# A change to a kernel

A Trainium2 kernel in Tile for eight cores. Each change is traced through the code before it is run; then its result is given, and at the end why.

## The inputs

From the reference program:

~~~python
kernel_name = 'mk_recurrent_d1_jaxref_r4_9cc255'
~~~

The reference program's inputs, by name, type and shape, before any split over the cores:

~~~text
L0_attn_u: bfloat16 [8, 1024, 256]
L0_attn_D: bfloat16 [256]
L0_attn_Lambda_re: bfloat16 [64]
L0_attn_Lambda_im: bfloat16 [64]
L0_attn_log_dt: bfloat16 [256]
L0_attn_W_re: bfloat16 [256, 64]
L0_attn_W_im: bfloat16 [256, 64]
L0_ffn_w_gate: bfloat16 [704, 256]
L0_ffn_w_up: bfloat16 [704, 256]
L0_ffn_w_down: bfloat16 [256, 704]
~~~

## The kernel

This version passes the check below.

~~~python
import numpy as np
import ml_dtypes
import concourse.bass as bass
from concourse import mybir
from concourse.libnrt import PhysicalAddress
from concourse.replica_groups import get_dma_mask_from_physical, logical_to_physical_core_id
AF = mybir.ActivationFunctionType
OP = mybir.AluOpType
AX = mybir.AxisListType
BF = mybir.dt.bfloat16
F32 = mybir.dt.float32
F16 = mybir.dt.float16
I16 = mybir.dt.int16
N_CORES = 8
GROUPS = [list(range(N_CORES))]
SHARD = ("core_a", "core_b", "hbm")
L, H, I, NS, LK = 1024, 256, 704, 64, 128
HC = H // N_CORES
IC = I // N_CORES
MAGIC = 1.5 * 2.0**32
FP_ONE = 2.0**14
def input_shard_spec():
    return {
        "L0_attn_u": (SHARD, None, None),
        "L0_attn_D": (SHARD,),
        "L0_attn_log_dt": (SHARD,),
        "L0_attn_W_re": (SHARD, None),
        "L0_attn_W_im": (SHARD, None),
        "L0_ffn_w_gate": (SHARD, None),
        "L0_ffn_w_up": (SHARD, None),
        "L0_ffn_w_down": (SHARD, None),
    }
def _constants():
    ident = np.concatenate([np.eye(128), np.eye(128)[::-1]], axis=1).astype(ml_dtypes.bfloat16)
    mul = np.concatenate([np.arange(16), 16 * np.arange(8), 16 * np.arange(8)])
    ph = np.array([[0.25] * 24 + [0.5] * 8, [0.0] * 16 + [0.5] * 8 + [0.75] * 8])
    kr = np.zeros((3 * HC + 2, HC, 32))
    for i in range(3):
        kr[HC * i + np.arange(HC), np.arange(HC)] = mul
    kr[3 * HC], kr[3 * HC + 1] = ph[0], ph[1]
    halves = np.zeros((2, 2, 128))
    halves[0, 0, :64], halves[1, 0, 64:] = 1.0, 1.0
    bf = ml_dtypes.bfloat16
    return ident, kr.reshape(3 * HC + 2, -1).astype(bf), halves.reshape(2, -1).astype(bf)
def kernel(tc, ins, outs):
    nc = tc.nc
    V, S, T, G = nc.vector, nc.scalar, nc.tensor, nc.gpsimd
    out = outs[0]
    ident_np, kr_np, halves_np = _constants()
    ident_d = nc.inline_tensor(ident_np, name="cident")
    kr_d = nc.inline_tensor(kr_np, name="ckr")
    halves_d = nc.inline_tensor(halves_np, name="chalves")
    groups = [(0, 2), (2, 2), (4, 2), (6, 1), (7, 1)]
    NG = len(groups)
    with (
        tc.sbuf_pool(name="keep", bufs=1) as keep,
        tc.sbuf_pool(name="work", bufs=2) as work,
        tc.psum_pool(name="ps", bufs=2) as ps,
        tc.tile_pool(name="dram", bufs=1, space=bass.MemoryType.DRAM) as dram,
    ):
        wgu_all = keep.tile([128, 4, 8, IC], BF, name="wgu_all")
        wd_all = keep.tile([128, 6, 8, HC], BF, name="wd_all")
        xa = keep.tile([128, 8, 8, HC], BF, name="xa")
        s_all = keep.tile([128, 8, 8, HC], BF, name="s_all")
        every = [keep.tile([128, 8, n * H], BF, name=f"every{g}") for g, (_, n) in enumerate(groups)]
        kp = dram.tile([HC, 384], BF, name="kp")
        idj = keep.tile([128, 256], BF, name="idj")
        kr = keep.tile([3 * HC + 2, HC * 32], BF, name="kr")
        kl = keep.tile([3 * HC + 2, 2, 128], BF, name="kl")
        x = keep.tile([128, 8, H], BF, name="x")
        wgu = keep.tile([IC, 2, H], BF, name="wgu")
        wd = keep.tile([2 * HC, 352], BF, name="wd")
        wri = keep.tile([HC, 2, 2, NS], BF, name="wri")
        ldt = keep.tile([3 * HC, 1], BF, name="ldt")
        lam = keep.tile([3 * HC, 2, 2, NS], BF, name="lam")
        dd = keep.tile([1, HC], BF, name="dd")
        S.preload_act_table_set("natural_log_exp_and_others")
        nc.sync.dma_start(out=wgu[:, 0, :], in_=ins["L0_ffn_w_gate"][:, :])
        nc.sync.dma_start(out=wgu[:, 1, :], in_=ins["L0_ffn_w_up"][:, :])
        xin = ins["L0_attn_u"][0].rearrange("(j p) c -> p j c", p=128)
        S.dma_start(out=x[:, 0:4, :], in_=xin[:, 0:4, :])
        S.dma_start(out=x[:, 4:8, :], in_=xin[:, 4:8, :])
        nc.sync.dma_start(out=idj[:], in_=ident_d[:, :])
        ident, flip = idj[:, 0:128], idj[:, 128:256]
        nc.sync.dma_start(out=wd[:, :], in_=ins["L0_ffn_w_down"][:, :].rearrange("r (h k) -> (r h) k", h=2))
        nc.sync.dma_start(out=kr[:], in_=kr_d[:, :])
        for i in range(3):
            G.dma_start(out=ldt[HC * i : HC * i + HC, :], in_=ins["L0_attn_log_dt"][:].unsqueeze(1))
        for i, nm in enumerate(("L0_attn_Lambda_re", "L0_attn_Lambda_im")):
            src = ins[nm][:].unsqueeze(0).unsqueeze(0).to_broadcast([3 * HC, 2, NS])
            S.dma_start(out=lam[:, i], in_=src)
        G.dma_start(out=kl[3 * HC :].rearrange("p a b -> p (a b)"), in_=halves_d[:, :])
        for d in range(2):
            G.dma_start(out=wri[:, 0, d, :], in_=ins["L0_attn_W_re"][:, :])
            G.dma_start(out=wri[:, 1, d, :], in_=ins["L0_attn_W_im"][:, :])
        G.dma_start(out=dd[:, :], in_=ins["L0_attn_D"][:].unsqueeze(0))
        m23 = 1.5 * 2.0**23
        m23c = keep.tile([128, 1], F32, name="m23c")
        V.memset(m23c[:], m23)
        zero = keep.tile([HC, 128], BF, name="zero")
        V.memset(zero[:], 0.0)
        e0 = keep.tile([1, 8], BF, name="e0")
        V.memset(e0[:], 0.0)
        V.memset(e0[:, 0:1], 1.0)
        dpad = keep.tile([1, HC, 16], BF, name="dpad")
        V.memset(dpad[:], 0.0)
        wdT = keep.tile([128, 3, 2, HC], BF, name="wdT")
        V.memset(wdT[:], 0.0)
        hq = [keep.tile([128, 2, 736], BF, name=f"hq{i}") for i in range(2)]
        for i in range(2):
            V.memset(hq[i][:, :, I:736], 0.0)
        for t in (0, 2):
            nc.sync.dma_start(out=kp[:, 128 * t : 128 * t + 128], in_=zero[:])
        pat = "p (b k e) -> p b k e"
        with tc.collective(
            replica_groups=GROUPS,
            shared_outs=[wgu_all[:], wd_all[:], xa[:], s_all[:]] + [e[:] for e in every],
            sems=4 + NG,
        ) as cc:
            def codes(src, p, n, tag, dsts):
                nb = n // 16
                am = work.tile([128, nb], F32, name=f"am{tag}")
                sc = work.tile([128, nb, 2], BF, name=f"sc{tag}")
                r1 = work.tile([128, nb], F32, name=f"r1{tag}")
                rs = work.tile([128, nb, 2], BF, name=f"rs{tag}")
                t16 = work.tile([128, n], F16, name=f"t16{tag}")
                V.tensor_reduce(
                    am[:p], src.rearrange("p (b j) -> p b j", j=16), axis=AX.X, op=OP.max,
                    apply_absolute_value=True,
                )
                yield
                V.tensor_scalar(
                    sc[:p], am[:p].unsqueeze(2).to_broadcast([p, nb, 2]),
                    FP_ONE / 6.0, FP_ONE * 1e-12, OP.mult, OP.max,
                )
                yield
                V.reciprocal(r1[:p], sc[:p, :, 0])
                yield
                V.tensor_copy(rs[:p], r1[:p].unsqueeze(2).to_broadcast([p, nb, 2]))
                yield
                V.tensor_tensor(
                    t16[:p].rearrange(pat, k=8, e=2), src.rearrange(pat, k=8, e=2),
                    rs[:p].unsqueeze(2).to_broadcast([p, nb, 8, 2]), OP.mult,
                )
                yield
                ti = t16[:p].bitcast(I16)
                V.tensor_scalar(ti, ti, MAGIC, MAGIC, OP.add, OP.subtract)
                yield
                m = n // len(dsts)
                for i, dst in enumerate(dsts):
                    V.tensor_tensor(
                        dst.rearrange(pat, k=8, e=2),
                        t16[:p, i * m : (i + 1) * m].rearrange(pat, k=8, e=2),
                        sc[:p, i * m // 16 : (i + 1) * m // 16].unsqueeze(2).to_broadcast(
                            [p, m // 16, 8, 2]
                        ),
                        OP.mult,
                    )
                    yield
            def weave(steps, fill):
                fill = list(fill)
                for _ in steps:
                    if fill:
                        fill.pop(0)()
                for f in fill:
                    f()
            wguq = keep.tile([IC, 2 * H], BF, name="wguq")
            wguT = keep.tile([128, 4, IC], BF, name="wguT")
            wdq = keep.tile([2 * HC, 352], BF, name="wdq")
            st = keep.tile([128, 8, 6], F32, name="st")
            ag = keep.tile([128, 8, 2], F32, name="ag")
            rstd = keep.tile([128, 8], F32, name="rstd")
            nmr = keep.tile([128, 8], F32, name="nmr")
            xn = keep.tile([128, 8, H], BF, name="xn")
            xs = keep.tile([128, 8, 8, HC], BF, name="xs")
            xq = keep.tile([128, 8, H], BF, name="xq")
            xqT = keep.tile([128, 2, 8, 128], BF, name="xqT")
            dt = keep.tile([3 * HC, 1], F32, name="dt")
            kv = keep.tile([3 * HC, 2, 128], F32, name="kv")
            kres = keep.tile([3 * HC, 2, 128], F32, name="kres")
            mag = keep.tile([128, 2, 512], F16, name="mag")
            rnd = keep.tile([128, 2, 512], F32, name="rnd")
            rr = keep.tile([128, 2, 512], F32, name="rr")
            sn = keep.tile([128, 2, 512], F16, name="sn")
            z = keep.tile([128, HC, 32], BF, name="z")
            v12 = keep.tile([128, HC, 2, 8], BF, name="v12")
            vv = keep.tile([128, HC, 8], BF, name="vv")
            taps = keep.tile([8, HC, 16], BF, name="taps")
            toep = keep.tile([128, HC, 256], BF, name="toep")
            sa = keep.tile([128, 8, 8, HC], BF, name="sa")
            def stat(j):
                return lambda: V.bn_stats(st[:, j, :], x[:, j, :])
            def aggr(q):
                def f():
                    for j in range(4 * q, 4 * q + 4):
                        V.bn_aggr(ag[:, j, :], st[:, j, :])
                return f
            def ln_scale(q):
                jq = slice(4 * q, 4 * q + 4)
                def f():
                    V.tensor_scalar(rstd[:, jq], ag[:, jq, 1], 1e-5, None, OP.add)
                    S.activation(rstd[:, jq], rstd[:, jq], AF.Ln)
                    S.activation(rstd[:, jq], rstd[:, jq], AF.Exp, scale=-0.5)
                return f
            def ln_shift(q):
                jq = slice(4 * q, 4 * q + 4)
                return lambda: V.scalar_tensor_tensor(
                    nmr[:, jq], ag[:, jq, 0], -1.0, rstd[:, jq], OP.mult, OP.mult
                )
            def norm_dve(j):
                V.tensor_scalar(
                    xn[:, j, :], x[:, j, :], ag[:, j, 0:1], rstd[:, j : j + 1], OP.subtract, OP.mult
                )
            def norm_act(j):
                S.activation(
                    xn[:, j, :], x[:, j, :], AF.Identity,
                    bias=nmr[:, j : j + 1], scale=rstd[:, j : j + 1],
                )
            def x_codes(g):
                gj = slice(4 * g, 4 * g + 4)
                return codes(
                    xn[:, gj, :].rearrange("p a b -> p (a b)"), 128, 4 * H, "x",
                    [xq[:, gj, :].rearrange("p a b -> p (a b)")],
                )
            def x_transpose(g):
                px = ps.tile([128, 2, 4, 128], BF, name="tp")
                for j in range(4):
                    for kt in range(2):
                        T.transpose(
                            px[:, kt, j, :], xq[:, 4 * g + j, 128 * kt : 128 * kt + 128], ident
                        )
                return lambda: S.copy(xqT[:, :, 4 * g : 4 * g + 4, :], px[:])
            def x_flip(q):
                pr = ps.tile([128, 2, 512], F32, name="big")
                for i in range(2):
                    j = 4 * q + 2 * i
                    T.matmul(
                        pr[:, i, :], lhsT=flip, rhs=xn[:, j : j + 2, :].rearrange("p a b -> p (a b)"),
                        start=True, stop=True,
                    )
                S.copy(
                    xs[:, :, 4 * q : 4 * q + 4, :].rearrange("p s j c -> p j s c"),
                    pr[:].rearrange("p a b -> p (a b)").rearrange("p (j s c) -> p j s c", j=4, s=8),
                )
            hs, pos, gts, gtu, obs = {}, {}, {}, {}, {}
            def stage_a(g, t):
                j0, n = groups[g]
                for half, name in ((0, "sg"), (1, "up")):
                    pg = ps.tile([128, 2, 512], F32, name="big")
                    pgf = pg[:].rearrange("p a b -> p (a b)")
                    for kt in range(2):
                        wv = wgu_all[:, 2 * kt + half].rearrange("p r m -> p (r m)")
                        for c0, c1 in ((0, 512), (512, I)):
                            T.matmul(
                                pgf[:, c0:c1], lhsT=xqT[:, kt, j0 + t, :], rhs=wv[:, c0:c1],
                                start=kt == 0, stop=kt == 1,
                            )
                    dst = work.tile([128, I], BF, name=name)
                    if half == 0:
                        S.activation(dst[:], pgf[:, 0:I], AF.Silu)
                        gts[g, t] = dst
                    else:
                        S.copy(dst[:], pgf[:, 0:I])
                        gtu[g, t] = dst
            def hprod(g, t):
                def f():
                    if g not in hs:
                        hs[g] = keep.tile([128, groups[g][1], I], BF, name=f"hh{g}")
                    V.tensor_tensor(hs[g][:, t, :], gts[g, t][:], gtu[g, t][:], OP.mult)
                return f
            def stage_b(g):
                n = groups[g][1]
                return codes(
                    hs[g][:].rearrange("p a b -> p (a b)")[:, 0 : n * I], 128, n * I, f"h{n}",
                    [hq[g % 2][:, t, 0:I] for t in range(n)],
                )
            def stage_c(g):
                n = groups[g][1]
                po = pos[g] = ps.tile([128, 2, H], F32, name="ob")
                hTs = []
                for t in range(n):
                    ph = ps.tile([128, 6, 128], BF, name="tp")
                    for c in range(6):
                        k0 = 352 * (c % 2) + 128 * (c // 2)
                        T.transpose(ph[:, c, :], hq[g % 2][:, t, k0 : k0 + 128], ident)
                    hT = work.tile([128, 6, 128], BF, name="hT")
                    S.copy(hT[:], ph[:])
                    hTs.append(hT)
                for t in range(n):
                    for c in range(6):
                        T.matmul(
                            po[:, t, :], lhsT=hTs[t][:, c, :],
                            rhs=wd_all[:, c].rearrange("p r m -> p (r m)"),
                            start=c == 0, stop=c == 5,
                        )
                gs = pos[g] = keep.tile([128, n, H], BF, name=f"gs{g}")
                S.activation(gs[:], po[:, 0:n], AF.Silu)
            def stage_d(g):
                j0, n = groups[g]
                gs = pos[g]
                ob = keep.tile([128, n, H], BF, name=f"ob{g}")
                gv = gs[:].rearrange("p j (r c) -> p j r c", r=8)
                def mul():
                    V.tensor_tensor(
                        gv, gv, s_all[:, :, j0 : j0 + n, :].rearrange("p r j c -> p j r c"), OP.mult
                    )
                def add():
                    V.tensor_tensor(ob[:], gs[:], x[:, j0 : j0 + n, :], OP.add)
                    obs[g] = ob
                return [mul, add]
            def gather(arm):
                rank = arm.logical % N_CORES
                root = PhysicalAddress.from_phys(logical_to_physical_core_id(arm.logical - rank))
                for g, (j0, n) in enumerate(groups):
                    ob, sem = obs[g], cc.sems[4 + g]
                    if rank:
                        cc.remote_dma(
                            every[g][:, rank, :], ob[:].rearrange("p a b -> p (a b)"),
                            remote_sem=sem, pid=root.pnc, routing_id=root.rid,
                            dma_engine_mask=get_dma_mask_from_physical(arm.pa.phys, root.phys),
                        )
                        continue
                    rows = slice(128 * j0, 128 * (j0 + n))
                    nc.sync.dma_start(
                        out=out[0, rows, :].rearrange("(t p) c -> p t c", p=128), in_=ob[:]
                    )
                    inc = sum(
                        get_dma_mask_from_physical(
                            logical_to_physical_core_id(arm.logical + r), root.phys
                        ).bit_count()
                        for r in range(1, N_CORES)
                    )
                    cc.wait_inc(sem, inc, acquire=[every[g][:]])
                    for t in range(n):
                        j = j0 + t
                        nc.sync.dma_start(
                            out=out[1:, 128 * j : 128 * j + 128, :].rearrange("r p c -> p r c"),
                            in_=every[g][:, 1:, t * H : (t + 1) * H],
                        )
            def convolve(i):
                pc = ps.tile([128, 2, 512], F32, name="big")
                pcf = pc[:].rearrange("p a b -> p (a b)")
                pcv = pcf.rearrange("p (h b j) -> p h b j", h=16, b=8)
                for hh in range(16):
                    h = 16 * i + hh
                    T.matmul(
                        pcv[:, hh], lhsT=toep[:, h, 0:128], rhs=xa[:, :, :, h], start=True, stop=False
                    )
                    T.matmul(
                        pcv[:, hh, :, 1:8], lhsT=toep[:, h, 128:256], rhs=xa[:, :, 0:7, h],
                        start=False, stop=True,
                    )
                S.copy(
                    sa[:, :, :, 16 * i : 16 * i + 16].rearrange("p b j h -> p (b j) h"),
                    pcf.rearrange("p (h f) -> p f h", h=16),
                )
            ET = mybir.EngineType
            order = tc.manual_schedule(engines={ET.PE, ET.Activation, ET.DVE, ET.Pool})
            with order:
                lamf = lam[:].rearrange("p i a b -> p i (a b)")
                S.activation(dt[:], ldt[:], AF.Exp)
                S.activation(kv[:, 1, :], lamf[:, 0, :], AF.Exp)
                G.tensor_scalar(
                    kv[:, 0, :], lamf[:, 1, :], 1.0 / (2 * np.pi), dt[:, 0:1], OP.mult, OP.mult
                )
                G.tensor_scalar(kv[:, 1, :], kv[:, 1, :], dt[:, 0:1], None, OP.mult)
                G.tensor_copy(kl[: 3 * HC], kv[:])
                G.tensor_tensor(kres[:], kv[:], kl[: 3 * HC], OP.subtract)
                for i in (1, 2):
                    G.tensor_copy(kl[HC * i : HC * i + HC], kres[HC * i : HC * i + HC])
                G.tensor_tensor(kres[2 * HC :], kres[2 * HC :], kl[2 * HC : 3 * HC], OP.subtract)
                G.tensor_copy(kl[2 * HC : 3 * HC], kres[2 * HC :])
                G.tensor_copy(dpad[:, :, 0], dd[:])
                weave(
                    codes(wgu[:].rearrange("p a b -> p (a b)"), IC, 2 * H, "w1", [wguq[:]]),
                    [stat(0), stat(1), stat(2), stat(3), aggr(0), ln_scale(0)],
                )
                pt = ps.tile([128, 4, IC], BF, name="tp")
                for kt in range(2):
                    for gu in range(2):
                        T.transpose(
                            pt[:, 2 * kt + gu, :],
                            wguq[:, gu * H + kt * 128 : gu * H + kt * 128 + 128],
                            ident[:IC, :IC],
                        )
                S.copy(wguT[:], pt[:])
                inc0 = cc.remote_dma_broadcast_einops(
                    wgu_all[:], wguT[:], remote_sem=cc.sems[0], repeat="R p a m -> S p a R m"
                )
                cc.wait_inc(cc.sems[0], inc0, acquire=[wgu_all[:]])
                stat(4)()
                stat(5)()
                ln_shift(0)()
                norm_dve(0)
                norm_dve(1)
                norm_act(2)
                norm_act(3)
                stat(6)()
                stat(7)()
                aggr(1)()
                ln_scale(1)()
                pth = ps.tile([128, 2, 512], F32, name="big")
                pdc = ps.tile([128, 2, 512], F32, name="big")
                for q in range(2):
                    T.matmul(
                        pth[:, q, :], lhsT=kl[:, 0, :], rhs=kr[:, 512 * q : 512 * q + 512],
                        start=True, stop=True,
                    )
                for q in range(2):
                    T.matmul(
                        pdc[:, q, :], lhsT=kl[:, 1, :], rhs=kr[:, 512 * q : 512 * q + 512],
                        start=True, stop=True,
                    )
                pw = ps.tile([128, 2, HC], BF, name="ob")
                for q in range(2):
                    T.transpose(
                        pw[:, q, :], wri[:, q].rearrange("p a b -> p (a b)"), ident[:HC, :HC]
                    )
                S.activation(rnd[:], pth[:], AF.Identity, bias=m23c[:, 0:1])
                S.activation(mag[:], pdc[:], AF.Exp, scale=-1.0)
                w2 = codes(wd[:], 2 * HC, 352, "w2", [wdq[:]])
                step2 = lambda: next(w2, None)
                weave(x_codes(0), [step2] * 4 + [ln_shift(1)] + [step2] * 3)
                for _ in w2:
                    pass
                for j in range(4, 8):
                    norm_act(j)
                S.preload_act_table_set("silu_and_others")
                x_transpose(0)()
                pt2 = ps.tile([128, 3, 2 * HC], BF, name="ob")
                for c, w in enumerate((128, 128, 96)):
                    T.transpose(
                        pt2[:w, c, :], wdq[:, 128 * c : 128 * c + w], ident[: 2 * HC, : 2 * HC]
                    )
                for c0, c1, w in ((0, 2, 128), (2, 3, 96)):
                    S.copy(wdT[:w, c0:c1], pt2[:w, c0:c1].rearrange("p c (r h) -> p c h r", h=2))
                inc1 = cc.remote_dma_broadcast_einops(
                    wd_all[:], wdT[:].rearrange("p c h r -> p (c h) r"),
                    remote_sem=cc.sems[1], repeat="R p a m -> S p a R m",
                )
                V.scalar_tensor_tensor(rr[:], rnd[:], m23, pth[:], OP.subtract, OP.subtract)
                S.activation(sn[:], rr[:], AF.Sin, scale=-6.2831845)
                stage_a(0, 0)
                x_flip(0)
                stage_a(0, 1)
                x_flip(1)
                inc2 = cc.remote_dma_broadcast_einops(
                    xa[:].rearrange("p r j c -> p r (j c)"), xs[:].rearrange("p s j c -> p s (j c)"),
                    remote_sem=cc.sems[2], rearrange="R P S F -> S P R F",
                )
                cc.wait_inc(cc.sems[1], inc1, acquire=[wd_all[:]])
                cc.wait_inc(cc.sems[2], inc2, acquire=[xa[:]])
                def tap0():
                    V.tensor_tensor(
                        z[:].rearrange("p h m -> p (h m)"), mag[:].rearrange("p a b -> p (a b)"),
                        sn[:].rearrange("p a b -> p (a b)"), OP.mult,
                    )
                def tap1():
                    V.tensor_tensor(
                        v12[:], z[:, :, 16:32].rearrange("p h (q a) -> p h q a", q=2),
                        pw[:].rearrange("p q h -> p h q").unsqueeze(3).to_broadcast([128, HC, 2, 8]),
                        OP.mult,
                    )
                def tap2():
                    V.tensor_tensor(vv[:], v12[:, :, 0, :], v12[:, :, 1, :], OP.add)
                weave(x_codes(1), [tap0, lambda: None, tap1, tap2, hprod(0, 0), lambda: None, hprod(0, 1)])
                pk = ps.tile([8, HC, 16], F32, name="ob")
                T.matmul(
                    pk[:].rearrange("p h b -> p (h b)"), lhsT=e0[:],
                    rhs=dpad[:].rearrange("p h b -> p (h b)"), start=True, stop=False,
                )
                for h in range(HC):
                    T.matmul(
                        pk[:, h, :], lhsT=vv[:, h, :], rhs=z[:, h, 0:16],
                        start=False, stop=h == HC - 1,
                    )
                S.copy(taps[:], pk[:])
                kpv = kp[:]
                nc.sync.dma_start(
                    out=kpv.rearrange("h (t a b) -> t a h b", t=3, a=8)[1], in_=taps[:]
                )
                for i in range(2):
                    nc.sync.dma_start(
                        out=toep[:, 16 * i : 16 * i + 16, :],
                        in_=bass.AP(
                            kpv.tensor, kpv.offset + 16 * i * 384 + 1,
                            [[1, 128], [384, 16], [1, 256]],
                        ),
                    )
                stage_a(1, 0)
                x_transpose(1)()
                stage_a(1, 1)
                weave(stage_b(0), [lambda: None, lambda: None, hprod(1, 0), lambda: None, hprod(1, 1)])
                stage_a(2, 0)
                stage_c(0)
                stage_a(2, 1)
                weave(stage_b(1), [hprod(2, 0), lambda: None, hprod(2, 1)])
                convolve(0)
                stage_a(3, 0)
                convolve(1)
                inc3 = cc.remote_dma_broadcast_einops(
                    s_all[:].rearrange("p r j c -> p r (j c)"),
                    sa[:].rearrange("p s j c -> p s (j c)"),
                    remote_sem=cc.sems[3], rearrange="R P S F -> S P R F",
                )
                cc.wait_inc(cc.sems[3], inc3, acquire=[s_all[:]])
                stage_c(1)
                stage_a(4, 0)
                weave(stage_b(2), [hprod(3, 0), hprod(4, 0)] + stage_d(0))
                stage_c(2)
                weave(stage_b(3), [lambda: None] + stage_d(1))
                stage_c(3)
                weave(stage_b(4), [lambda: None, lambda: None] + stage_d(2))
                stage_c(4)
                for f in stage_d(3) + stage_d(4):
                    f()
                for arm in tc.SwitchCoreId([ET.Pool, ET.SP], n=128):
                    gather(arm)
~~~

## The check

Each version is built for the chip and then run in the instruction-level simulator with its race detector on. The run must end, and the outputs must be finite and agree with the reference within bounds. A version can fail by a data race, a semaphore race, a deadlock, NaN or inf, wrong values, a read of memory that it has not written, or a refusal by the build. The simulator fills memory that was never written with NaN and refuses most reads of bytes that still belong to an earlier tile. Tile gives a tile its slot at its first write; tiles of one tag take their slots in the order in which the code first writes them, while other ready work may be reordered; a deadlock over slots is found when the kernel is built.

## Change 1, to the kernel above

~~~diff
--- before.py
+++ after.py
@@ -74,25 +74,28 @@
         ldt = keep.tile([3 * HC, 1], BF, name="ldt")
         lam = keep.tile([3 * HC, 2, 2, NS], BF, name="lam")
         dd = keep.tile([1, HC], BF, name="dd")
-        S.preload_act_table_set("natural_log_exp_and_others")
         nc.sync.dma_start(out=wgu[:, 0, :], in_=ins["L0_ffn_w_gate"][:, :])
-        nc.sync.dma_start(out=wgu[:, 1, :], in_=ins["L0_ffn_w_up"][:, :])
+        S.dma_start(out=wgu[:, 1, :], in_=ins["L0_ffn_w_up"][:, :])
         xin = ins["L0_attn_u"][0].rearrange("(j p) c -> p j c", p=128)
         S.dma_start(out=x[:, 0:4, :], in_=xin[:, 0:4, :])
         S.dma_start(out=x[:, 4:8, :], in_=xin[:, 4:8, :])
+        S.preload_act_table_set("natural_log_exp_and_others")
         nc.sync.dma_start(out=idj[:], in_=ident_d[:, :])
         ident, flip = idj[:, 0:128], idj[:, 128:256]
-        nc.sync.dma_start(out=wd[:, :], in_=ins["L0_ffn_w_down"][:, :].rearrange("r (h k) -> (r h) k", h=2))
         nc.sync.dma_start(out=kr[:], in_=kr_d[:, :])
-        for i in range(3):
-            G.dma_start(out=ldt[HC * i : HC * i + HC, :], in_=ins["L0_attn_log_dt"][:].unsqueeze(1))
+        nc.sync.dma_start(
+            out=wd[:, :], in_=ins["L0_ffn_w_down"][:, :].rearrange("r (h k) -> (r h) k", h=2)
+        )
+        G.dma_start(
+            out=ldt[:, :], in_=ins["L0_attn_log_dt"][:].unsqueeze(0).unsqueeze(2).to_broadcast([3, HC, 1])
+        )
         for i, nm in enumerate(("L0_attn_Lambda_re", "L0_attn_Lambda_im")):
-            src = ins[nm][:].unsqueeze(0).unsqueeze(0).to_broadcast([3 * HC, 2, NS])
-            S.dma_start(out=lam[:, i], in_=src)
+            G.dma_start(
+                out=lam[:, i], in_=ins[nm][:].unsqueeze(0).unsqueeze(0).to_broadcast([3 * HC, 2, NS])
+            )
         G.dma_start(out=kl[3 * HC :].rearrange("p a b -> p (a b)"), in_=halves_d[:, :])
-        for d in range(2):
-            G.dma_start(out=wri[:, 0, d, :], in_=ins["L0_attn_W_re"][:, :])
-            G.dma_start(out=wri[:, 1, d, :], in_=ins["L0_attn_W_im"][:, :])
+        for i, nm in enumerate(("L0_attn_W_re", "L0_attn_W_im")):
+            G.dma_start(out=wri[:, i], in_=ins[nm][:, :].unsqueeze(1).to_broadcast([HC, 2, NS]))
         G.dma_start(out=dd[:, :], in_=ins["L0_attn_D"][:].unsqueeze(0))
         m23 = 1.5 * 2.0**23
         m23c = keep.tile([128, 1], F32, name="m23c")
@@ -366,15 +369,13 @@
                 G.tensor_scalar(kv[:, 1, :], kv[:, 1, :], dt[:, 0:1], None, OP.mult)
                 G.tensor_copy(kl[: 3 * HC], kv[:])
                 G.tensor_tensor(kres[:], kv[:], kl[: 3 * HC], OP.subtract)
-                for i in (1, 2):
-                    G.tensor_copy(kl[HC * i : HC * i + HC], kres[HC * i : HC * i + HC])
-                G.tensor_tensor(kres[2 * HC :], kres[2 * HC :], kl[2 * HC : 3 * HC], OP.subtract)
-                G.tensor_copy(kl[2 * HC : 3 * HC], kres[2 * HC :])
-                G.tensor_copy(dpad[:, :, 0], dd[:])
+                nop = lambda: None
                 weave(
                     codes(wgu[:].rearrange("p a b -> p (a b)"), IC, 2 * H, "w1", [wguq[:]]),
-                    [stat(0), stat(1), stat(2), stat(3), aggr(0), ln_scale(0)],
-                )
+                    [nop, nop, stat(0), stat(1), stat(2), stat(3)],
+                )
+                aggr(0)()
+                ln_scale(0)()
                 pt = ps.tile([128, 4, IC], BF, name="tp")
                 for kt in range(2):
                     for gu in range(2):
@@ -388,6 +389,11 @@
                     wgu_all[:], wguT[:], remote_sem=cc.sems[0], repeat="R p a m -> S p a R m"
                 )
                 cc.wait_inc(cc.sems[0], inc0, acquire=[wgu_all[:]])
+                for i in (1, 2):
+                    G.tensor_copy(kl[HC * i : HC * i + HC], kres[HC * i : HC * i + HC])
+                G.tensor_tensor(kres[2 * HC :], kres[2 * HC :], kl[2 * HC : 3 * HC], OP.subtract)
+                G.tensor_copy(kl[2 * HC : 3 * HC], kres[2 * HC :])
+                G.tensor_copy(dpad[:, :, 0], dd[:])
                 stat(4)()
                 stat(5)()
                 ln_shift(0)()
@@ -399,6 +405,14 @@
                 stat(7)()
                 aggr(1)()
                 ln_scale(1)()
+                def keep_busy(n):
+                    warm = ps.tile([128, 512], F32, name="ob")
+                    for _ in range(n):
+                        T.matmul(
+                            warm[:], lhsT=ident, rhs=x[:, 0:2, :].rearrange("p a b -> p (a b)"),
+                            start=True, stop=True,
+                        )
+                keep_busy(5)
                 pth = ps.tile([128, 2, 512], F32, name="big")
                 pdc = ps.tile([128, 2, 512], F32, name="big")
                 for q in range(2):
@@ -416,16 +430,24 @@
                     T.transpose(
                         pw[:, q, :], wri[:, q].rearrange("p a b -> p (a b)"), ident[:HC, :HC]
                     )
+                keep_busy(14)
+                w2 = codes(wd[:], 2 * HC, 352, "w2", [wdq[:]])
+                step2 = lambda: next(w2, None)
+                def turns():
+                    V.scalar_tensor_tensor(rr[:], rnd[:], m23, pth[:], OP.subtract, OP.subtract)
+                def rest():
+                    ln_shift(1)()
+                    norm_dve(4)
+                    norm_dve(5)
+                weave(x_codes(0), [rest, step2, step2, step2, turns, step2, step2])
+                for _ in w2:
+                    pass
+                norm_act(6)
+                norm_act(7)
                 S.activation(rnd[:], pth[:], AF.Identity, bias=m23c[:, 0:1])
                 S.activation(mag[:], pdc[:], AF.Exp, scale=-1.0)
-                w2 = codes(wd[:], 2 * HC, 352, "w2", [wdq[:]])
-                step2 = lambda: next(w2, None)
-                weave(x_codes(0), [step2] * 4 + [ln_shift(1)] + [step2] * 3)
-                for _ in w2:
-                    pass
-                for j in range(4, 8):
-                    norm_act(j)
                 S.preload_act_table_set("silu_and_others")
+                S.activation(sn[:], rr[:], AF.Sin, scale=-6.2831845)
                 x_transpose(0)()
                 pt2 = ps.tile([128, 3, 2 * HC], BF, name="ob")
                 for c, w in enumerate((128, 128, 96)):
@@ -438,8 +460,6 @@
                     wd_all[:], wdT[:].rearrange("p c h r -> p (c h) r"),
                     remote_sem=cc.sems[1], repeat="R p a m -> S p a R m",
                 )
-                V.scalar_tensor_tensor(rr[:], rnd[:], m23, pth[:], OP.subtract, OP.subtract)
-                S.activation(sn[:], rr[:], AF.Sin, scale=-6.2831845)
                 stage_a(0, 0)
                 x_flip(0)
                 stage_a(0, 1)
~~~

### Trace

1. The hunks, in order.
   - Loads: `wgu[:, 1, :]` moves to the `S` queue. The log/exp preload moves after the `x` loads. `wd` and `kr` swap. `ldt` becomes one DMA from a `[3, HC, 1]` broadcast. `lam` moves to `G`. `wri` becomes two broadcast DMAs.
   - Weights weave: the `stat` fills shift by two `nop`s. `aggr(0)` and `ln_scale(0)` follow the weave.
   - The `kl` residual copies and `dpad` copy move below the first `wait_inc`.
   - `keep_busy(5)` and `keep_busy(14)` are added, with PSUM tag `ob` and a tile `[128, 512]` F32.
   - The `x_codes(0)` weave gets new fills `rest` and `turns`. `norm_act(6)` and `norm_act(7)` follow. The activations that write `rnd` and `mag` move below the weave. `sn` moves up after the silu preload.
   - The old `rr` and `sn` lines after `inc1` are removed.

2. Loads. Does each destination still get all its bytes? `wgu` halves 0 and 1 go by two queues into disjoint columns, and `codes` reads both after Tile's waits. `lam[:, i]` is `[96, 2, 64]` against a source `[96, 2, 64]`. `wri[:, i]` is `[32, 2, 64]` against `[32, 2, 64]`; `d` is now the broadcast dim, so `wri[:, i, 0]` and `wri[:, i, 1]` still hold the same rows. A repeated source is allowed for a DMA, as the Trainium skill's DMA page says; only destinations must name each element once.

3. `ldt`: the out is `[96, 1]` and the in is `[3, 32, 1]`. Both have 96 elements in the same order: index 32*i + h receives log_dt[h], which is what the three old DMAs wrote. Whether the builder accepts unequal ranks is not shown by any printed line; the destination's partition is its own dim 0, so the addressing is sound. A residual doubt about a build refusal remains.

4. First weave. `codes` with one destination yields 7 times, so the fills run after yields 1 to 6: `nop`, `nop`, stat 0 to 3. `aggr(0)` then reads `st[:, 0..3]`, all written. `ln_scale(0)` writes `rstd[:, 0:4]`, and later `ln_shift(0)` and `norm_dve(0)` read it. This closes.

5. `kl` copies. Who reads `kl` first? The `pth` matmul, `lhsT=kl[:, 0, :]`, is written after the moved block. Inside the block, `kl[32:64]` and `kl[64:96]` take `kres`. Then `kres[64:]` subtracts `kl[64:96]`, and the result is copied back. This is the old order on Pool. Between Pool ops Tile supplies the waits. `dpad[:, :, 0]` is read by the `pk` matmul much later. This closes.

6. `keep_busy`. Is the operand legal and is there a slot? `lhsT=ident` is 128 by 128 BF, and the rhs is `x[:, 0:2, :]`, 512 columns BF. The output is 512 fp32, 2 KiB, one bank. Tags: `big` 4 KiB x 2 is 4 banks, `tp` 2 banks, `ob` 2 banks, for 8 in all. `warm` does not raise the `ob` slot size, since `po` is already 2 KiB. Each matmul has `start=True, stop=True` and none of the results is read.

7. Could the `ob` order close a cycle? The first writes run `warm`, `pw`, `warm`, `pt2`, `pk`. The first `warm` is released after its fifth matmul, so the second `warm` gets that slot behind PE work that is already done. `pw` is held until `tap1`. `pt2` can use the second `warm`'s slot. Even if it had to take `pw`'s slot, `tap1` needs `z`, `mag`, `sn` and `pw`; on ScalarE `sn` stands before the `wdT` copies, so `tap1` does not need `pt2`. No cycle is found.

8. `x_codes(0)` weave. The fills are `[rest, step2, step2, step2, turns, step2, step2]`, one per yield. After yield 1, `rest` runs `ln_shift(1)`, `norm_dve(4)` and `norm_dve(5)`; `ag` and `rstd` 4 to 7 come from `aggr(1)` and `ln_scale(1)` above. After yields 2, 3 and 4 three `w2` steps run. After yield 5, `turns` runs. After yields 6 and 7 two more `w2` steps run, and `for _ in w2` finishes the rest. `norm_act(6)` and `norm_act(7)` read `nmr[:, 6]` and `nmr[:, 7]`, written by `ln_shift(1)`. `xn[:, 4..7]` is complete before `x_flip(1)` and `x_codes(1)`.

9. `turns` traced: `V.scalar_tensor_tensor(rr[:], rnd[:], m23, pth[:], OP.subtract, OP.subtract)`. It reads `pth`, which the two matmuls above have written. It also reads `rnd`. Who writes `rnd` before this call? `weave` calls `fill.pop(0)()` immediately, so the instruction is traced inside the weave. The only writer of `rnd` is `S.activation(rnd[:], pth[:], AF.Identity, bias=m23c[:, 0:1])`. In the old code it stood before the weave; now it stands after `weave`, after `for _ in w2` and after both `norm_act` lines.

10. Could something still put the write first? Tile derives dependencies from the order in which the code traces instructions: here the DVE read is first, and the ScalarE write becomes a write after a read that must wait for it. The manual schedule covers both engines but keeps only each engine's own order; it is by that dependency that nothing moves the write ahead. `rnd` is a `keep` tile with `bufs=1` and a name of its own, and no other line in the kernel writes it. At the read the tile has had no first write, so it has neither slot nor data.

11. What follows if the read goes through? The bytes would be unwritten or a NaN fill. `rr` would carry that into `sn`, `z` and the taps. The read of `rnd` comes before any of these, on every core and every schedule.

12. Remaining places. `mag` and `sn` are now written before `tap0` reads them. `pth` and `pdc` are held in both `big` slots until the `turns`, `rnd` and `mag` instructions; `stage_a(0, 0)` asks for `big` after that. The ScalarE chain ahead of it does not wait on `stage_a`.

13. Weighing: the `ldt` shape is only a possible refusal. The read of `rnd` ahead of its only writer is certain in traced order. The forecast is failure by a read of memory never written, with NaN onward as the secondary reading.

Verdict before the run: it reads memory that it has not written, or goes out of bounds (chance of passing: 3 in 100).

### Result

The version read memory that it had not written, or went out of bounds.

~~~text
concourse.bass_interp.WorkerFailure: Worker process crashed during simulation: 4 (exit code 1), 5 (exit code 1)
Worker 4 raised RuntimeError: Attempt to read data for sbuf tensor rnd_175 (id: 47) accessed memory that's uninitialized
(The other workers' errors are in this exception's `raised`, and on stderr.)
~~~

## Trying a fix

Step 9 of the trace found this fault. Worker 4's RuntimeError names sbuf tensor rnd_175 (id: 47), the `rnd` tile that `turns` reads. The printed message also lists worker 5, without its error. Only the write of `rnd` has to precede the weave; `mag` may stay below it.

~~~diff
--- before.py
+++ after.py
@@ -432,4 +432,5 @@
                     )
                 keep_busy(14)
+                S.activation(rnd[:], pth[:], AF.Identity, bias=m23c[:, 0:1])
                 w2 = codes(wd[:], 2 * HC, 352, "w2", [wdq[:]])
                 step2 = lambda: next(w2, None)
@@ -445,5 +446,4 @@
                 norm_act(6)
                 norm_act(7)
-                S.activation(rnd[:], pth[:], AF.Identity, bias=m23c[:, 0:1])
                 S.activation(mag[:], pdc[:], AF.Exp, scale=-1.0)
                 S.preload_act_table_set("silu_and_others")
~~~

`rnd` is now written before `turns` reads it, and `sn` still follows `rr`. The new wait of DVE on ScalarE closes no cycle: `rnd` needs only `m23c` and `pth`, and PE and Pool reach `pth` without anything from the weave. PSUM and SBUF totals stay the same. The failing version got past the build, so the `ldt` shape was accepted. A second fault in the moved loads or in `keep_busy` is possible but none is found. Chance of passing: 90 in 100.

The patched version passed the check.

The pass confirms that `rnd` now has its writer before `turns`, and that the rest of change 1 passes with it; the patched version was not run on a chip. The patch cures the fault. It gives up the place of `rnd` behind `norm_act(6)` and `norm_act(7)`. "Only the write of `rnd` has to precede the weave" is too strict: it has to precede `turns`, so an earlier fill would also do.

## Why change 1 failed

The rule is Tile's: dependencies follow traced order, so in straight code, outside a loop, a write traced after a read can only wait for that read and never feeds it. In the original kernel the `rnd` activation stood above the whole weave and the `rr` line far below it, so that order was right.

A chip would be harmed too: by the code, `rr`, `sn`, `z` and the taps would be computed from whatever bytes lay in `rnd` (not run).

The trace in hindsight. The forecast was right, and by the real cause. Steps 9 and 10 decided it.

Step 7 holds: with two `ob` slots, the first `warm` and `pw` take one each, the second `warm` reuses the first's, and `pt2` would then take either that one once released or `pw`'s. `tap1` reads `z` and `pw` directly and needs `mag` and `sn` through `z`; none of these waits on `pt2`.

Step 5 answers "Who reads `kl` first?" with the `pth` matmul, but `G.tensor_tensor(kres[:], kv[:], kl[: 3 * HC], OP.subtract)` reads it earlier, above the moved block. The step's conclusion stands, since the matmul still comes after the whole Pool chain.

Step 3 left the `ldt` ranks as a possible refusal. The results settle it: the failing version was built and simulated, and the patched version keeps that DMA and passes.

To carry over. When a change defers a producer past a weave of generator steps and callbacks, expand the weave into traced order and check that each callback's operands, here `rnd`, have their writer above the point where the callback is called.
